# Rebalancing of the first attention phase between the scalar and vector engines: value-copy placement, deferred low-half split of Q and K, score scale folded into the exponential, and finer job pacing

A Trainium2 kernel in raw Bass, reviewed for correctness before it was run.

## The reference

~~~python
import numpy as np
import jax
import jax.numpy as jnp
def _softmax(x, axis=-1):
    return jax.nn.softmax(x, axis=axis)
def _gelu(x):
    return jax.nn.gelu(x, approximate=True)
def _silu(x):
    return jax.nn.silu(x)
def _sigmoid(x):
    return jax.nn.sigmoid(x)
def _layernorm(x, axis=-1, eps=1e-05):
    m = jnp.mean(x, axis=axis, keepdims=True)
    v = jnp.var(x, axis=axis, keepdims=True)
    return (x - m) / jnp.sqrt(v + eps)
def _scatter_add(tgt, idx, src, axis=0):
    return tgt.at[idx].add(src)
def _segment_sum(src, seg, n):
    return jax.ops.segment_sum(src, seg, n)
kernel_name = 'mk_hybrid_d1_jaxref_r4_891d67'
def setup_inputs(seed: int=0):
    np.random.seed(seed)
    _w = jnp.asarray
    def _L0_attn_a_setup():
        import jax, jax.numpy as jnp
        import numpy as np
        from math import log2, floor
        HEADS = 16
        DIM_HEAD = 64
        SCALE = DIM_HEAD ** (-0.5)
        def _get_slopes(heads):
            def pow2_slopes(n):
                start = 2 ** (-2 ** (-(log2(n) - 3)))
                return [start * start ** i for i in range(n)]
            if log2(heads).is_integer():
                return pow2_slopes(heads)
            c = 2 ** floor(log2(heads))
            return pow2_slopes(c) + pow2_slopes(2 * c)[0::2][:heads - c]
        key = jax.random.key(seed)
        k1, k2, k3 = jax.random.split(key, 3)
        b, n, dim = (2, 512, 256)
        inner = HEADS * DIM_HEAD
        x = jax.random.normal(k1, (b, n, dim), dtype=jnp.float32)
        w_qkv = jax.random.normal(k2, (dim, 3 * inner), dtype=jnp.float32) * dim ** (-0.5)
        w_out = jax.random.normal(k3, (inner, dim), dtype=jnp.float32) * inner ** (-0.5)
        b_out = jnp.zeros((dim,), dtype=jnp.float32)
        return {'x': x, 'w_qkv': w_qkv, 'w_out': w_out, 'b_out': b_out}
    _L0_attn_a_in = _L0_attn_a_setup()
    def _L0_attn_b_setup():
        import jax, jax.numpy as jnp
        import numpy as np
        INF_APPROX = 1e+30
        ROTARY_BASE = 10000.0
        D_HEAD = 128
        def _rope(x, base=ROTARY_BASE):
            _, length, _, width = x.shape
            half = width // 2
            positions = jnp.arange(length, dtype=x.dtype)
            dims = jnp.arange(half, dtype=x.dtype)
            ang_freqs = jnp.power(base, -dims / half)
            radians = positions[:, None] * ang_freqs[None, :]
            cos = jnp.cos(radians)[None, :, None, :]
            sin = jnp.sin(radians)[None, :, None, :]
            even, odd = jnp.split(x, 2, axis=-1)
            return jnp.concatenate([even * cos - odd * sin, even * sin + odd * cos], axis=-1)
        key = jax.random.key(seed)
        k1, k2, k3, k4, k5 = jax.random.split(key, 5)
        B, T, M, H, D = (2, 1024, 256, 8, 128)
        n_layer = 24
        x = jax.random.normal(k1, (B, T, M), dtype=jnp.float32)
        std_qkv = M ** (-0.5)
        std_o = (M * 2 * n_layer) ** (-0.5)
        w_aq = jnp.zeros((M, H, D), dtype=jnp.float32)
        w_ak = std_qkv * jax.random.normal(k3, (M, H, D), dtype=jnp.float32)
        w_av = std_qkv * jax.random.normal(k4, (M, H, D), dtype=jnp.float32)
        w_ao = std_o * jax.random.normal(k5, (H, D, M), dtype=jnp.float32)
        return {'x': x, 'w_aq': w_aq, 'w_ak': w_ak, 'w_av': w_av, 'w_ao': w_ao}
    _L0_attn_b_in = _L0_attn_b_setup()
    def _L0_ffn_setup():
        import jax, jax.numpy as jnp
        import numpy as np
        B, S, D = (2, 256, 256)
        E, K, I = (8, 2, 256)
        LIMIT = 7.0
        ALPHA = 1.702
        def _swiglu(t, limit):
            glu = jnp.minimum(t[..., ::2], limit)
            lin = jnp.clip(t[..., 1::2], -limit, limit)
            return glu * jax.nn.sigmoid(ALPHA * glu) * (lin + 1.0)
        key = jax.random.key(seed)
        k0, k1, k2, k3 = jax.random.split(key, 4)
        return {'x': jax.random.normal(k0, (B, S, D), jnp.float32), 'norm_w': jnp.ones((D,), jnp.float32), 'gate_w': jax.random.normal(k1, (E, D), jnp.float32) / np.sqrt(D).astype(np.float32), 'gate_b': jnp.zeros((E,), jnp.float32), 'mlp1_w': jax.random.normal(k2, (E, 2 * I, D), jnp.float32) / np.sqrt(D).astype(np.float32), 'mlp1_b': jnp.zeros((E, 2 * I), jnp.float32), 'mlp2_w': jax.random.normal(k3, (E, D, I), jnp.float32) / np.sqrt(I).astype(np.float32), 'mlp2_b': jnp.zeros((E, D), jnp.float32)}
    _L0_ffn_in = _L0_ffn_setup()
    _d = {'L0_attn_a_x': _L0_attn_a_in['x'], 'L0_attn_a_w_qkv': _L0_attn_a_in['w_qkv'], 'L0_attn_a_w_out': _L0_attn_a_in['w_out'], 'L0_attn_a_b_out': _L0_attn_a_in['b_out'], 'L0_attn_b_w_aq': _L0_attn_b_in['w_aq'], 'L0_attn_b_w_ak': _L0_attn_b_in['w_ak'], 'L0_attn_b_w_av': _L0_attn_b_in['w_av'], 'L0_attn_b_w_ao': _L0_attn_b_in['w_ao'], 'L0_ffn_norm_w': _L0_ffn_in['norm_w'], 'L0_ffn_gate_w': _L0_ffn_in['gate_w'], 'L0_ffn_gate_b': _L0_ffn_in['gate_b'], 'L0_ffn_mlp1_w': _L0_ffn_in['mlp1_w'], 'L0_ffn_mlp1_b': _L0_ffn_in['mlp1_b'], 'L0_ffn_mlp2_w': _L0_ffn_in['mlp2_w'], 'L0_ffn_mlp2_b': _L0_ffn_in['mlp2_b']}
    _x0 = _d['L0_attn_a_x']
    _d['L0_attn_a_x'] = jax.random.normal(jax.random.fold_in(jax.random.key(seed), 1), (8, 512, 256), dtype=_x0.dtype)
    del _x0
    return _d
def reference(L0_attn_a_x, L0_attn_a_w_qkv, L0_attn_a_w_out, L0_attn_a_b_out, L0_attn_b_w_aq, L0_attn_b_w_ak, L0_attn_b_w_av, L0_attn_b_w_ao, L0_ffn_norm_w, L0_ffn_gate_w, L0_ffn_gate_b, L0_ffn_mlp1_w, L0_ffn_mlp1_b, L0_ffn_mlp2_w, L0_ffn_mlp2_b):
    def _L0_attn_a_ref(x, w_qkv, w_out, b_out):
        import jax, jax.numpy as jnp
        import numpy as np
        from math import log2, floor
        HEADS = 16
        DIM_HEAD = 64
        SCALE = DIM_HEAD ** (-0.5)
        def _get_slopes(heads):
            def pow2_slopes(n):
                start = 2 ** (-2 ** (-(log2(n) - 3)))
                return [start * start ** i for i in range(n)]
            if log2(heads).is_integer():
                return pow2_slopes(heads)
            c = 2 ** floor(log2(heads))
            return pow2_slopes(c) + pow2_slopes(2 * c)[0::2][:heads - c]
        b, n, _ = x.shape
        qkv = x @ w_qkv
        q, k, v = jnp.split(qkv, 3, axis=-1)
        def to_heads(t):
            return t.reshape(b, n, HEADS, DIM_HEAD).transpose(0, 2, 1, 3)
        q, k, v = map(to_heads, (q, k, v))
        q = q * SCALE
        sim = jnp.einsum('bhid,bhjd->bhij', q, k)
        slopes = jnp.asarray(_get_slopes(HEADS), dtype=sim.dtype)[:, None, None]
        i = jnp.arange(n)
        rel = -jnp.abs(i[None, :] - i[:, None]).astype(sim.dtype)
        sim = sim + rel[None, :, :] * slopes
        causal = jnp.triu(jnp.ones((n, n), dtype=bool), 1)
        mask_value = -jnp.finfo(sim.dtype).max
        sim = jnp.where(causal, mask_value, sim)
        attn = jax.nn.softmax(sim, axis=-1)
        out = jnp.einsum('bhij,bhjd->bhid', attn, v)
        out = out.transpose(0, 2, 1, 3).reshape(b, n, HEADS * DIM_HEAD)
        return out @ w_out + b_out
    def _L0_attn_b_ref(x, w_aq, w_ak, w_av, w_ao):
        import jax, jax.numpy as jnp
        import numpy as np
        INF_APPROX = 1e+30
        ROTARY_BASE = 10000.0
        D_HEAD = 128
        def _rope(x, base=ROTARY_BASE):
            _, length, _, width = x.shape
            half = width // 2
            positions = jnp.arange(length, dtype=x.dtype)
            dims = jnp.arange(half, dtype=x.dtype)
            ang_freqs = jnp.power(base, -dims / half)
            radians = positions[:, None] * ang_freqs[None, :]
            cos = jnp.cos(radians)[None, :, None, :]
            sin = jnp.sin(radians)[None, :, None, :]
            even, odd = jnp.split(x, 2, axis=-1)
            return jnp.concatenate([even * cos - odd * sin, even * sin + odd * cos], axis=-1)
        B, T, M = x.shape
        q = jnp.einsum('btm,mhd->bthd', x, w_aq)
        k = jnp.einsum('btm,mhd->bthd', x, w_ak)
        v = jnp.einsum('btm,mhd->bthd', x, w_av)
        q = _rope(q)
        k = _rope(k)
        s = jnp.einsum('bihd,bjhd->bhij', q, k) / D_HEAD
        i = jnp.arange(T)[:, None]
        j = jnp.arange(T)[None, :]
        mask = (i < j).astype(x.dtype)[None, None, :, :]
        s = s - jnp.asarray(INF_APPROX, x.dtype) * mask
        p = jax.nn.softmax(s, axis=-1)
        o = jnp.einsum('bhij,bjhd->bihd', p, v)
        r = jnp.einsum('bihd,hdm->bim', o, w_ao)
        return r
    def _L0_ffn_ref(x, norm_w, gate_w, gate_b, mlp1_w, mlp1_b, mlp2_w, mlp2_b):
        import jax, jax.numpy as jnp
        import numpy as np
        B, S, D = (2, 256, 256)
        E, K, I = (8, 2, 256)
        LIMIT = 7.0
        ALPHA = 1.702
        def _swiglu(t, limit):
            glu = jnp.minimum(t[..., ::2], limit)
            lin = jnp.clip(t[..., 1::2], -limit, limit)
            return glu * jax.nn.sigmoid(ALPHA * glu) * (lin + 1.0)
        eps = jnp.finfo(x.dtype).eps
        h = x * jax.lax.rsqrt(jnp.mean(x * x, axis=-1, keepdims=True) + eps) * norm_w
        flat = h.reshape(-1, D)
        logits = flat @ gate_w.T + gate_b
        vals, idx = jax.lax.top_k(logits, K)
        wts = jax.nn.softmax(vals, axis=-1)
        t1 = jnp.einsum('td,efd->tef', flat, mlp1_w) + mlp1_b
        act = _swiglu(t1, LIMIT)
        y = jnp.einsum('tei,edi->ted', act, mlp2_w) + mlp2_b
        sel = jnp.take_along_axis(y, idx[:, :, None], axis=1)
        out = jnp.sum(sel * wts[:, :, None], axis=1).reshape(x.shape)
        return x + out
    x = L0_attn_a_x
    x = x + _L0_attn_a_ref(_layernorm(x, axis=-1), L0_attn_a_w_qkv, L0_attn_a_w_out, L0_attn_a_b_out)
    x = x + _L0_ffn_ref(_layernorm(x, axis=-1), L0_ffn_norm_w, L0_ffn_gate_w, L0_ffn_gate_b, L0_ffn_mlp1_w, L0_ffn_mlp1_b, L0_ffn_mlp2_w, L0_ffn_mlp2_b)
    x = x + _L0_attn_b_ref(_layernorm(x, axis=-1), L0_attn_b_w_aq, L0_attn_b_w_ak, L0_attn_b_w_av, L0_attn_b_w_ao)
    x = x + _L0_ffn_ref(_layernorm(x, axis=-1), L0_ffn_norm_w, L0_ffn_gate_w, L0_ffn_gate_b, L0_ffn_mlp1_w, L0_ffn_mlp1_b, L0_ffn_mlp2_w, L0_ffn_mlp2_b)
    return x
_drawn_inputs = setup_inputs
def setup_inputs(seed=0):
    import zlib
    import numpy as np
    out = dict(_drawn_inputs(seed))
    spreads = {'L0_attn_a_b_out': (0.0, 0.1),
     'L0_attn_b_w_aq': (0.0, 0.8),
     'L0_ffn_norm_w': (1.0, 0.2),
     'L0_ffn_gate_b': (0.0, 0.1),
     'L0_ffn_mlp1_b': (0.0, 0.1),
     'L0_ffn_mlp2_b': (0.0, 0.1)}
    factors = {'L0_attn_b_w_ak': 8.0}
    for name, (base, spread) in spreads.items():
        noise = np.random.default_rng([zlib.crc32(name.encode()), seed]).standard_normal(out[name].shape)
        drawn = base * np.exp(spread * noise) if base else spread * noise
        out[name] = jnp.asarray(drawn.astype(out[name].dtype))
    for name, factor in factors.items():
        out[name] = (out[name] * factor).astype(out[name].dtype)
    return out
~~~

## The kernel before

This version passed the check below.

Parts that the change does not touch are left out, as marked.

~~~python
from contextlib import ExitStack
from math import log2
import numpy as np
import concourse.bass as bass
from concourse import mybir
F32 = mybir.dt.float32
F32R = mybir.dt.float32r
I32 = mybir.dt.int32
U32 = mybir.dt.uint32
ALU = mybir.AluOpType
ACT = mybir.ActivationFunctionType
AX = mybir.AxisListType.X
NB, N, D = 8, 512, 256
TT = N // 128
NT = NB * TT
E, HID = 8, 256
NS = 2 * NT + E - 1
NSP = 72
WIDE = 1280
OFF = [0, 128, 384, 768]
PTO = [0, 512, 1024, 896]
LIMIT, ALPHA = 7.0, 1.702
C_ID, C_IOTA, C_TRI, C_P, C_TOK, C_I8 = 0, 128, 256, 384, 385, 417
C_N = 432
class Sem:
    def __init__(self, h, step):
        self.h, self.step, self.n = h, step, 0
    def tick(self):
        self.n += self.step
        return (self, self.n)
class Queue:
    def __init__(self):
        self.items, self.waited = [], {}
    def wait(self, *tokens):
        for t in tokens:
# ... lines 36 to 40 left out
            s, v = t
            if self.waited.get(id(s), 0) < v:
                self.waited[id(s)] = v
                self.items.append(lambda e, s=s, v=v: e.wait_ge(s.h, v))
    def go(self, fn, *tokens, sig=None):
        self.wait(*tokens)
# ... lines 47 to 49 left out
        t = sig.tick()
        self.items.append(lambda e: fn(e).then_inc(sig.h, sig.step))
        return t
    def play(self, e):
        for f in self.items:
            f(e)
def program(nc, T):
    ctx = ExitStack()
    PE, AC, DV, PO, SP = Queue(), Queue(), Queue(), Queue(), Queue()
    sems = {}
    def S(name, step=1):
        if name not in sems:
            sems[name] = Sem(ctx.enter_context(nc.semaphore(name)), step)
# ... lines 63 to 65 left out
    def dram(name, shape):
        return nc.dram_tensor(name, shape, F32).ap()
    with ctx:
        def sb(name, shape, dt=F32, c=ctx):
            return c.enter_context(nc.sbuf_tensor(name, shape, dt))
        bank = [ctx.enter_context(nc.psum_tensor(f"bank{i}", [128, 512], F32)) for i in range(8)]
# ... lines 72 to 91 left out
        WO = sb("WO", [128, 8, D])
# ... lines 93 to 134 left out
        def attention(ph, start, t_prev):
            A = ph == 0
            HU = 2 if A else 1
            KD = 64 if A else 128
            NU = NB * 8
# ... lines 140 to 142 left out
            with c:
                tab = b("tab", [128, 16, 512]) if A else b("tab", [128, 3, 512])
                X = b("X", [128, 2, TT, D])
# ... lines 146 to 149 left out
                V = b("V", [128, 2, TT, 512])
                NP = 3 if A else 2
                P = b("P", [128, NP, WIDE])
                PT = b("PT", [128, 2, WIDE])
                OT = b("OT", [128, 8, 512])
# ... lines 155 to 172 left out
                if A:
                    xl = xn
                else:
                    xl = b("xl", [128, TT, D])
                    rp = b("rp", [128, 2, 2, 512])
                    rf = b("rf", [128, 2, 512])
                    yg = b("yg", [128, 4, 2, D])
                jobs = []
                k0 = dma(X[:, 0], T["x"][0].rearrange("(t p) d -> p t d", p=128), "d_x0") if A else None
                if A:
                    for _ in split_weights(0, [OT[:, i] for i in range(8)], [None] * 8, None):
# ... lines 184 to 187 left out
                if start:
                    for q in (PE, AC, DV, PO):
                        q.wait(start)
                t_x, t_xT, xT_used = {}, {}, [None]
                t_q, t_v, qk_used, v_used = {}, {}, {}, {}
                p_ready, p_exp, p_used = {}, {}, {}
                pt_ready, pt_used, ot_used = {}, {}, {}
                bank_free = {i: None for i in range(8)}
                t_y, t_xpre = {}, {}
                B_Q, B_S, B_T, B_O, B_M = (0, 1), (2, 3), (4, 5), 6, 7
                cnt = {"s": 0, "t": 0}
                def tick(n=1):
                    while jobs and n:
                        n -= 1
                        if next(jobs[0], jobs) is jobs:
                            jobs.pop(0)
                def need(what, key):
                    while key not in what:
                        tick()
                def load_x(bt):
                    k = bt % 2
                    free = t_y.get(bt - 2)
                    if A and bt == 0:
                        t_x[bt] = k0
                        return
# ... lines 213 to 216 left out
                    tx = dma(X[:, k], prev[bt], f"d_x{k}", free)
                    for t in range(TT):
                        g = bt * TT + t
                        yield
                        a = DV.go(lambda e, k=k, t=t, g=g: e.scalar_tensor_tensor(
                            X[:, k, t], yg[:, t, 0], w1[:, g:g + 1], X[:, k, t], ALU.mult, ALU.add), tx, t_yg[g],
                            sig=S("v_cb"))
                        yg_free[t] = DV.go(lambda e, k=k, t=t, g=g: e.scalar_tensor_tensor(
                            X[:, k, t], yg[:, t, 1], w2[:, g:g + 1], X[:, k, t], ALU.mult, ALU.add), a, sig=S("v_cb"))
                    t_x[bt] = yg_free[TT - 1]
                t_yg, yg_free = {}, [None] * TT
                def gather_y(bt):
                    for t in range(TT):
                        g = bt * TT + t
                        for j in range(2):
                            t_yg[g] = PO.go(lambda e, t=t, j=j, g=g: e.indirect_dma_start(
                                yg[:, t, j, :], None, yD[0], bass.IndirectOffsetOnAxis(ap=dI[:, j, g:g + 1], axis=0)),
                                yg_free[t], t_prev, sig=S(f"d_yg{t}", 16))
                        yield
                def norm(src, dst, ready, free):
                    ts = None
                    for t in range(TT):
                        ts = DV.go(lambda e, t=t: e.bn_stats(st[:, t], src(t)), ready, sig=S("v_st"))
                        if t % 2:
                            yield
                    for t in range(TT):
                        ta = DV.go(lambda e, t=t: e.bn_aggr(mv[:, t], st[:, t]), ts, sig=S("v_ag"))
                    tp = PO.go(lambda e: e.tensor_scalar(ve[:], mv[:, :, 1], 1e-5, None, ALU.add), ta, sig=S("p_ve"))
                    tp = PO.go(lambda e: e.tensor_tensor(rstd[:], ve[:], mhalf[:], ALU.pow), tp, sig=S("p_rs"))
                    yield
                    yield
                    for t in range(TT):
                        tn = DV.go(lambda e, t=t: e.tensor_scalar(dst[:, t], src(t), mv[:, t, 0:1], rstd[:, t:t + 1],
                                                                  ALU.subtract, ALU.mult), tp, free, sig=S("v_xn"))
                        if t % 2:
                            yield
                    return tn
                t_xn, xn_used, xl_used = {}, [None], [None]
                def pre(bt):
                    k = bt % 2
                    tn = yield from norm(lambda t: X[:, k, t], xn, t_x[bt], xn_used[0])
                    t_xpre[bt] = tn
                    if A:
# ... lines 260 to 263 left out
                def transpose4(src, kc, ready):
                    for t in range(TT):
                        tp = PE.go(lambda e, t=t: e.transpose(bank[B_M][:, t * 128:(t + 1) * 128],
                                                             src[:, t, kc * 128:(kc + 1) * 128], ident),
                                   ready, bank_free[B_M], sig=S("m_tr") if t == TT - 1 else None)
                    return tp
                def xpose(bt, kc):
                    need(t_xn, bt)
                    tp = transpose4(xn, kc, t_xn[bt])
                    if kc == 1:
                        xn_used[0] = tp
                    a = AC.go(lambda e: e.copy(xTh[:, kc], bank[B_M][:]), tp, xT_used[0], sig=S("a_xT"))
                    v = DV.go(lambda e: e.tensor_tensor(xTl[:, kc], bank[B_M][:], xTh[:, kc].bitcast(F32),
                                                        ALU.subtract), a, xT_used[0], sig=S("v_xT"))
                    bank_free[B_M] = [v]
                    t_xT[bt] = [a, v]
                def mm3(out, lh, ll, rh, rl, first, last, sig, *tok):
                    PE.go(lambda e: e.matmul(out, lh, rh, start=first, stop=False), *tok)
                    PE.go(lambda e: e.matmul(out, lh, rl, start=False, stop=False))
                    return PE.go(lambda e: e.matmul(out, ll, rh, start=False, stop=last), sig=sig if last else None)
                def proj_v(u, ts4):
                    bt, p = divmod(u, 8)
                    g = u // 4
                    vk = g % 2
                    c0 = 2048 + (p // 4) * 512
                    for t in ts4:
                        bk = bank[B_Q[t % 2]]
                        ts = slice(t * 128, (t + 1) * 128)
                        for kc in range(2):
                            tp = mm3(bk[:], xTh[:, kc, ts], xTl[:, kc, ts], Wh[:, kc, c0:c0 + 512],
                                     Wl[:, kc, c0:c0 + 512], kc == 0, kc == 1, S("m_v"), wsplit[(ph, 4 + p // 4)], t_xT[bt],
                                     bank_free[B_Q[t % 2]])
                        a = AC.go(lambda e, t=t, bk=bk: e.copy(V[:, vk, t], bk[:]), tp, v_used.get(g - 2),
                                  sig=S("a_v"))
                        bank_free[B_Q[t % 2]] = [a]
                        t_v.setdefault(g, []).append(a)
                    xT_used[0] = tp
                def proj_qk(u, j):
                    bt, p = divmod(u, 8)
                    k = u % 2
                    H, L = ((Qh, Ql), (Kh, Kl))[j]
                    bk = bank[B_Q[j]]
                    c0 = j * 1024 + p * 128
                    for kc in range(2):
                        tp = mm3(bk[:], Wh[:, kc, c0:c0 + 128], Wl[:, kc, c0:c0 + 128], xTh[:, kc], xTl[:, kc],
                                 kc == 0, kc == 1, S("m_qk"), wsplit[(ph, 2 * j + p // 4)], t_xT[bt], bank_free[B_Q[j]])
                    xT_used[0] = tp
                    used = qk_used.get(u - 2)
                    t_q.setdefault(u, [])
                    if A:
                        sc = 0.125 if j == 0 else 1.0
                        a = AC.go(lambda e: e.activation(H[:, k], bk[:], ACT.Copy, scale=sc), tp, used, sig=S("a_qk"))
                        v = DV.go(lambda e: e.scalar_tensor_tensor(
                            L[:, k], bk[:], sc, H[:, k].bitcast(F32), ALU.mult, ALU.subtract), a, used, sig=S("v_qk"))
                        bank_free[B_Q[j]] = [v]
                        t_q[u] += [a, v]
                        return
                    rj = rp[:, j]
                    DV.go(lambda e: e.tensor_tensor(rj[:, 0], bk[:], tab[:, 1], ALU.mult), tp, rope_free[j], sig=S("v_rp"))
                    DV.go(lambda e: e.tensor_tensor(rj[0:64, 1], bk[64:128, :], tab[64:128, 2], ALU.mult), sig=S("v_rp"))
                    v = DV.go(lambda e: e.tensor_tensor(rj[64:128, 1], bk[0:64, :], tab[0:64, 2], ALU.mult),
                              sig=S("v_rp"))
                    bank_free[B_Q[j]] = [v]
                    g = PO.go(lambda e: e.tensor_tensor(rf[:, j], rj[:, 0], rj[:, 1], ALU.add), v, rf_free[j],
                              sig=S("p_rf"))
                    rope_free[j] = rope_done[j] = g
                def proj(u, early=lambda: None):
                    if u % 4 == 0:
                        early()
                        proj_v(u, range(TT))
                    proj_qk(u, 0)
                    if u % 4:
                        early()
                    proj_qk(u, 1)
                rope_done = [None, None]
                def rope_split(u):
                    k = u % 2
                    for j, (H, L) in enumerate(((Qh, Ql), (Kh, Kl))):
                        used = qk_used.get(u - 2)
                        a = AC.go(lambda e, H=H, j=j: e.copy(H[:, k], rf[:, j]), rope_done[j], used, sig=S("a_qk"))
                        l = PO.go(lambda e, H=H, L=L, j=j: e.tensor_tensor(
                            L[:, k], rf[:, j], H[:, k].bitcast(F32), ALU.subtract), a, used, sig=S("p_lo"))
                        rf_free[j] = [a, l]
                        t_q[u] += [a, l]
                rope_free, rf_free = [None, None], [None, None]
                def scores(h, between=()):
                    between = list(between)
                    u, hl = divmod(h, HU)
                    k = u % 2
                    r = slice(64 * hl, 64 * hl + 64) if A else slice(0, 128)
                    pb = h % NP
                    tb = tab[:, h % 16] if A else tab[:, 0]
                    for t in reversed(range(TT)):
                        s = B_S[cnt["s"] % 2]
                        cnt["s"] += 1
                        w = (t + 1) * 128
                        ts = slice(t * 128, w)
                        tp = mm3(bank[s][:, 0:w], Qh[r, k, ts], Ql[r, k, ts], Kh[r, k, 0:w], Kl[r, k, 0:w],
                                 True, True, S("m_s"), t_q[u], bank_free[s])
                        v = DV.go(lambda e, s=s, w=w, t=t: e.tensor_tensor_reduce(
                            out=P[:, pb, OFF[t]:OFF[t] + w], in0=bank[s][:, 0:w], in1=tb[:, 512 - w:512], scale=1.0,
                            scalar=-3e38, op0=ALU.add, op1=ALU.max, accum_out=mx[:, pb, t:t + 1]),
                            tp, t_tab, p_used.get(h - NP), sig=S("v_mx"))
                        bank_free[s] = [v]
                        if between:
                            between.pop(0)()
                        tick()
                    qk_used[u] = tp
                    sc = 1.0 if A else 1.0 / 128
                    t_nm[h] = DV.go(lambda e: e.tensor_scalar(nm[:, pb], mx[:, pb], -sc, None, ALU.mult), v, sig=S("v_nm"))
                t_nm = {}
                def exps(h):
                    pb = h % NP
                    sc = 1.0 if A else 1.0 / 128
                    for t in range(TT):
                        ps = P[:, pb, OFF[t]:OFF[t] + (t + 1) * 128]
                        a = AC.go(lambda e, ps=ps, t=t: e.activation(ps, ps, ACT.Exp, bias=nm[:, pb, t:t + 1], scale=sc,
                                                                     accum_out=rs[:, pb, t:t + 1]), t_nm[h], sig=S("a_exp"))
                    p_exp[h] = a
                def scale(h):
                    pb = h % NP
                    r = DV.go(lambda e: e.reciprocal(rc[:, pb], rs[:, pb]), p_exp[h], sig=S("v_rc"))
                    for t in range(TT):
                        ps = P[:, pb, OFF[t]:OFF[t] + (t + 1) * 128]
                        v = DV.go(lambda e, ps=ps, t=t: e.tensor_scalar(ps, ps, rc[:, pb, t:t + 1], None, ALU.mult),
                                  r, sig=S("v_sc"))
                    p_ready[h] = v
                def flip(h):
                    pb = h % NP
                    pt = h % 2
                    pt_ready[h] = []
                    def part(cs):
# ... lines 396 to 398 left out
                        for cc in cs:
                            for t in range(cc, TT):
                                lastone = cc == cs[-1] and t == TT - 1
                                tp = PE.go(lambda e, at=at, s=s, t=t, cc=cc: e.transpose(
                                    bank[s][:, at:at + 128], P[:, pb, OFF[t] + cc * 128:OFF[t] + cc * 128 + 128], ident),
                                    p_ready[h], bank_free[s], sig=S("m_t") if lastone else None)
                                at += 128
                        dst = PT[:, pt, PTO[cs[0]]:PTO[cs[0]] + at]
                        x = AC.go(lambda e: e.copy(dst, bank[s][:, 0:at]), tp, pt_used.get(h - 2), sig=S("a_pt"))
                        bank_free[s] = [x]
                        p_used[h] = tp
                        pt_ready[h].append(x)
                    return [lambda cs=cs: part(cs) for cs in ((0,), (1, 3), (2,))]
                def attend(u):
                    bt, p = divmod(u, 8)
                    g = u // 4
                    vk = g % 2
                    o = bank[B_O]
                    for cc in range(TT):
                        for hl in range(HU):
                            h = u * HU + hl
                            col = (u % 4) * 128 + hl * 64
                            w = 512 - cc * 128
                            out = o[64 * hl:64 * hl + 64, cc * 128:512] if A else o[:, cc * 128:512]
                            lastone = cc == TT - 1 and hl == HU - 1
                            tp = PE.go(lambda e, out=out, cc=cc, col=col, h=h, w=w: e.matmul(
                                out, V[:, vk, cc, col:col + KD], PT[:, h % 2, PTO[cc]:PTO[cc] + w],
                                start=cc == 0, stop=cc == TT - 1), pt_ready[h], t_v[g], bank_free[B_O],
                                sig=S("m_o") if lastone else None)
                    for hl in range(HU):
                        pt_used[u * HU + hl] = tp
                    if u % 4 == 3:
                        v_used[g] = tp
                    a = AC.go(lambda e: e.copy(OT[:, p], o[:]), tp, ot_used.get(bt - 1), sig=S("a_o"))
                    bank_free[B_O] = [a]
                    if p == 7:
                        t_ot[bt] = a
                t_ot = {}
                t_x1 = {}
                def outproj(bt, half):
                    k = bt % 2
                    for t2 in range(2):
                        t = half * 2 + t2
                        for ch in range(8):
                            tp = PE.go(lambda e, t=t, t2=t2, ch=ch: e.matmul(
                                bank[B_M][:, t2 * 256:t2 * 256 + 256], OT[:, ch, t * 128:(t + 1) * 128], WO[:, ch],
                                start=ch == 0, stop=ch == 7), t_ot[bt], t_wo, bank_free[B_M],
                                sig=S("m_y") if t2 == 1 and ch == 7 else None)
                    if half == 1:
                        ot_used[bt] = tp
                    add_x(bt, half, tp)
                def add_x(bt, half, tp):
                    k = bt % 2
                    v = DV.go(lambda e: e.tensor_tensor(X[:, k, 2 * half:2 * half + 2], bank[B_M][:].rearrange(
                        "p (t d) -> p t d", t=2), X[:, k, 2 * half:2 * half + 2], ALU.add), tp, t_xpre[bt], sig=S("v_x1"))
                    bank_free[B_M] = [v]
                    if half:
                        t_x1[bt] = v
                hold = {"hh": None, "xs": None, "xl": None, "hT": None, "lg": None}
                t_hh = {}
                def gate_norm(bt):
                    k = bt % 2
                    tn = yield from norm(lambda t: X[:, k, t], xl, t_x1[bt], (xn_used if A else xl_used)[0])
                    for t in range(TT):
                        ta = AC.go(lambda e, t=t: e.activation(xs[:, t], xl[:, t], ACT.Square,
                                                               accum_out=ss[:, t:t + 1]), tn, hold["xs"], sig=S("a_ss"))
                    tg = PO.go(lambda e: e.tensor_scalar(ve[:], ss[:], 1.0 / D, float(np.finfo(np.float32).eps),
                                                         ALU.mult, ALU.add), ta, sig=S("p_v2"))
                    tg = PO.go(lambda e: e.tensor_tensor(r2[:], ve[:], mhalf[:], ALU.pow), tg, sig=S("p_r2"))
                    yield
                    yield
                    yield
                    for t in range(TT):
                        th = DV.go(lambda e, t=t: e.scalar_tensor_tensor(hh[:, t], xl[:, t], r2[:, t:t + 1], nw[:],
                                                                         ALU.mult, ALU.mult), tg, hold["hh"], sig=S("v_h"))
                        if t % 2:
                            yield
                    tx = PO.go(lambda e: e.tensor_tensor(xs[:], X[:, k], xl[:], ALU.add), ta, tn, sig=S("p_xs"))
                    (xn_used if A else xl_used)[0] = [th, tx]
                    t_y[bt] = [tx]
                    dh = dma(hD[ph].rearrange("(b t p) d -> b p t d", p=128, t=TT)[bt], hh[:], "d_h", th)
# ... lines 480 to 483 left out
                t_hT = {}
                def gate_flip(bt, kc):
                    need(t_hh, bt)
                    tp = transpose4(hh, kc, t_hh[bt])
                    a = AC.go(lambda e: e.copy(hT[:, kc], bank[B_M][:]), tp, hold["hT"], sig=S("a_hT"))
                    bank_free[B_M] = [a]
                    t_hT[bt] = a
                    if kc == 1:
                        hold["hh"] = hold["hh"] + [tp]
                def gate_top(bt):
                    for t in range(TT):
                        for kc in range(2):
                            tp = PE.go(lambda e, t=t, kc=kc: e.matmul(
                                bank[B_M][:, t * E:(t + 1) * E], hT[:, kc, t * 128:(t + 1) * 128], gw[:, kc],
                                start=kc == 0, stop=kc == 1), t_hT[bt], bank_free[B_M],
                                sig=S("m_lg") if t == TT - 1 and kc == 1 else None)
                    hold["hT"] = tp
                    v = DV.go(lambda e: e.tensor_tensor(lg[:], bank[B_M][:, 0:TT * E].rearrange("p (t k) -> p t k", k=E),
                                                        gb[:].rearrange("p (a k) -> p a k", a=1).broadcast_to(
                                                            [128, TT, E]), ALU.add), tp, hold["lg"], sig=S("v_lg"))
                    bank_free[B_M] = [v]
                    jobs.append(top(bt, v))
                def top(bt, v):
                    yield
                    for t in range(TT):
                        v1 = DV.go(lambda e, t=t: e.max(v8[:, t], lg[:, t]), v, sig=S("v_m8"))
                    yield
                    for t in range(TT):
                        v2 = DV.go(lambda e, t=t: e.max_index(i8[:, t], v8[:, t], lg[:, t]), v1, sig=S("v_i8"))
                    yield
                    v2 = DV.go(lambda e: e.tensor_copy(if8[:], i8[:]), v2, sig=S("v_if"))
                    v3 = DV.go(lambda e: e.tensor_tensor(dv[:], v8[:, :, 1], v8[:, :, 0], ALU.subtract), v1, sig=S("v_dv"))
                    g0 = bt * TT
                    io = cst[:, C_I8:C_I8 + E].rearrange("p (a k) -> p a k", a=1).broadcast_to([128, TT, E])
                    for j, M in enumerate((M1, M2)):
                        m = DV.go(lambda e, j=j, M=M: e.tensor_tensor(
                            M[:, g0:g0 + TT], io, if8[:, :, j:j + 1].broadcast_to([128, TT, E]), ALU.is_equal),
                            v2, sig=S("v_M"))
                    a = AC.go(lambda e: e.activation(dv[:], dv[:], ACT.Exp), v3, sig=S("a_ev"))
                    yield
                    yield
                    v4 = DV.go(lambda e: e.tensor_scalar(w1[:, g0:g0 + TT], dv[:], 1.0, None, ALU.add), a, sig=S("v_w"))
                    v5 = DV.go(lambda e: e.reciprocal(w1[:, g0:g0 + TT], w1[:, g0:g0 + TT]), v4, sig=S("v_w"))
                    v6 = DV.go(lambda e: e.tensor_tensor(w2[:, g0:g0 + TT], w1[:, g0:g0 + TT], dv[:], ALU.mult), v5,
                               sig=S("v_w"))
                    hold["lg"] = v6
                    t_M[bt] = m
                t_M = {}
                if not A:
                    jobs.append(gather_y(0))
                jobs.append(load_x(0))
                jobs.append(pre(0))
                xpose(0, 0)
                xpose(0, 1)
                proj(0)
                if not A:
                    rope_split(0)
                for h in range(HU):
                    scores(h)
                    exps(h)
                proj(1)
                if not A:
                    rope_split(1)
                for h in range(HU):
                    scale(h)
                PF = 2 if A else 3
                for u in range(NU):
                    bt, p = divmod(u, 8)
                    nx = bt + 1 < NB
                    if A and p == 2 and nx:
                        jobs.append(load_x(bt + 1))
                    if not A and p == 0:
                        if bt >= 1:
                            outproj(bt - 1, 0)
                    for hl in range(HU):
                        h = u * HU + hl
                        n = h + HU
                        if n < NU * HU:
                            scores(n, flip(h))
                        else:
                            for f in flip(h):
                                f()
                        if not A and u >= 1 and u + 2 < NU:
                            rope_split(u + 2)
                        if n < NU * HU:
                            exps(n)
                        if A and HU <= n - 1 < NU * HU:
                            scale(n - 1)
                        if A and u + 2 < NU:
                            if u % 4 == 2:
                                proj_v(u + 2, (2 * hl, 2 * hl + 1))
                            proj_qk(u + 2, hl)
                        if A and p == 0 and bt >= 1:
                            outproj(bt - 1, hl)
                    if not A and p == 0 and bt >= 1:
                        outproj(bt - 1, 1)
                    if p == 0 and bt >= 1:
                        jobs.append(gate_norm(bt - 1))
                    if not A and p == 0 and nx:
                        if bt == 0:
                            jobs.append(gather_y(1))
                        jobs.append(load_x(bt + 1))
                        jobs.append(pre(bt + 1))
                    if bt >= 1 and p == PF:
                        gate_flip(bt - 1, 0)
                    if u == 0 and not A:
                        proj(2)
                        rope_split(2)
                    early = (lambda: scale(n)) if not A and n < NU * HU else (lambda: None)
                    if A:
                        pass
                    elif u + 3 < NU:
                        proj(u + 3, early)
                    else:
                        early()
                    if bt >= 1:
                        if p == PF:
                            gate_flip(bt - 1, 1)
                        elif p == PF + 1:
                            gate_top(bt - 1)
                    if A and p == 3 and nx:
                        jobs.append(pre(bt + 1))
                    if p == (5 if A else 4) and nx:
                        xpose(bt + 1, 0)
                    if u == (NU - 3 if A else NU - 4):
                        t_raw[ph] = load_raw(ph, xT_used[0])
                    tick()
                    attend(u)
                    tick()
                    if p == (5 if A else 4) and nx:
                        xpose(bt + 1, 1)
                    if not A and p == 5 and bt + 2 < NB:
                        jobs.append(gather_y(bt + 2))
                bt = NB - 1
                outproj(bt, 0)
                outproj(bt, 1)
                jobs.append(gate_norm(bt))
                gate_flip(bt, 0)
                gate_flip(bt, 1)
                gate_top(bt)
                need(t_M, bt)
# ... lines 625 to 627 left out
        def experts(ph, t_end, t_M, last):
# ... lines 629 to 631 left out
            with c:
# ... lines 633 to 635 left out
                BR = b("BR", [2, E * 768], F32R)
# ... lines 637 to 653 left out
                G = b("G", [128, 4, D])
# ... lines 655 to 660 left out
                AT = b("AT", [128, 2, 2, 128])
                Y = b("Y", [128, 2, D])
                for q in (PE, AC, DV, PO, SP):
                    q.wait(t_end)
                v = DV.go(lambda e: e.tensor_tensor(Ms[:], M1[:], M2[:], ALU.add), t_M, sig=S("r_v"))
# ... lines 666 to 672 left out
                for k in range(E):
                    vs = DV.go(lambda e, k=k: e.tensor_tensor_scan(inc[:, :, k], one[:], Tt[:, :, k], 0.0,
                                                                  ALU.mult, ALU.add), v, von, sig=S("r_v"))
                v1 = DV.go(lambda e: e.tensor_scalar(n8[:, 0], inc[:, NT - 1], 127.0, None, ALU.add), vs, sig=S("r_v"))
                v1 = DV.go(lambda e: e.tensor_copy(ni[:], n8[:, 0]), v1, sig=S("r_v"))
                v1 = DV.go(lambda e: e.tensor_single_scalar(ni[:], ni[:], 7, ALU.arith_shift_right), v1, sig=S("r_v"))
                v1 = DV.go(lambda e: e.tensor_copy(n8[:, 1], ni[:]), v1, sig=S("r_v"))
                v1 = DV.go(lambda e: e.tensor_tensor_scan(n8[:, 2], one[:, 0:E], n8[:, 1], 0.0, ALU.mult, ALU.add), v1,
                           sig=S("r_v"))
                t_inc = v1
                v1 = DV.go(lambda e: e.tensor_tensor(n8[:, 3], n8[:, 2], n8[:, 1], ALU.subtract), v1, sig=S("r_v"))
                v1 = DV.go(lambda e: e.tensor_scalar(n8[:, 3], n8[:, 3], 128.0, None, ALU.mult), v1, sig=S("r_v"))
                v2 = DV.go(lambda e: e.tensor_tensor(tmp[:], inc[:], Tt[:], ALU.subtract), vs, sig=S("r_v"))
# ... lines 686 to 823 left out
                for a in range(NS):
                    flip_a(a)
                    if a % 4 == 3:
                        next(more, None)
                    if a == 52 and not last:
                        wo_free[0] = dma(WO[:], T["wo"][1], "d_wo1")
                    if a + 3 < NS:
# ... lines 831 to 837 left out
                if last:
# ... lines 839 to 843 left out
                    for g in range(NT):
# ... lines 845 to 850 left out
                        x = DV.go(lambda e, s=s, g=g: e.scalar_tensor_tensor(
                            xr[:, s], yg[:, s, 0], w1[:, g:g + 1], xr[:, s], ALU.mult, ALU.add), tx, ty, sig=S("v_fin"))
                        x = DV.go(lambda e, s=s, g=g: e.scalar_tensor_tensor(
                            xr[:, s], yg[:, s, 1], w2[:, g:g + 1], xr[:, s], ALU.mult, ALU.add), x, sig=S("v_fin"))
                        o_free[s] = AC.go(lambda e, s=s, g=g: e.dma_start(outv[g], xr[:, s]), x, sig=S(f"d_out{s}", 16))
                    SP.wait(o_free)
                    AC.wait(o_free)
            ends = [(s, s.n) for n, s in sems.items() if s.n]
            return ends, t_yd
# ... lines 860 to 868 left out
        def _(e):
            AC.play(e)
        @block.vector
        def _(e):
# ... lines 873 to 876 left out
        @block.tensor
        def _(e):
            PE.play(e)
def constants():
    f = np.float32
    cst = np.zeros((128, C_N), f)
    p = np.arange(128)
    cst[:, C_ID:C_ID + 128] = np.eye(128)
    cst[:, C_IOTA:C_IOTA + 128] = p[None, :]
    cst[:, C_TRI:C_TRI + 128] = p[:, None] < p[None, :]
    cst[:, C_P] = p
    cst[:, C_TOK:C_TOK + NT] = np.arange(NT)[None, :] * 128 + p[:, None]
    cst[:, C_I8:C_I8 + 8] = np.arange(8)[None, :]
    start = 2 ** (-2 ** (-(log2(16) - 3)))
    slopes = np.array([start * start ** i for i in range(16)], f)
    c = np.arange(512)
    rel = -np.abs((c[None, :] - 384) - p[:, None]).astype(f)
    seen = (c[None, :] - 384) <= p[:, None]
    alibi = np.where(seen[None], rel[None] * slopes[:, None, None], f(-1e30)).astype(f)
    half = 64
    dims = np.arange(half, dtype=f)
    freq = np.power(f(10000.0), -dims / f(half)).astype(f)
    rad = np.arange(N, dtype=f)[:, None] * freq[None, :]
    cos, sin = np.cos(rad).astype(f).T, np.sin(rad).astype(f).T
    rope = np.zeros((128, 3, 512), f)
    rope[:, 0] = np.where(seen, f(0), f(-1e32))
    rope[:, 1] = np.concatenate([cos, cos])
    rope[:, 2] = np.concatenate([sin, -sin])
    return {"c_cst": cst, "c_alibi": np.ascontiguousarray(alibi.transpose(1, 0, 2)), "c_rope": rope}
def kernel(**inputs):
    import numpy as _np
    import concourse.bacc as _bacc
    from concourse import mybir as _mybir
    from concourse.bass_utils import run_bass_kernel_spmd as _run
    g = {k[3:]: _np.asarray(v) for k, v in inputs.items()}
    def rows(w):
        k = w.shape[0] // 128
# ... lines 914 to 932 left out
    for name, a in arrays.items():
        a = _np.ascontiguousarray(a)
        feed[f"in_{name}"] = a
        t[name] = nc.dram_tensor(f"in_{name}", a.shape, _mybir.dt.from_np(a.dtype), kind="ExternalInput").ap()
    t["out"] = nc.dram_tensor("out_0", (NB, N, D), F32, kind="ExternalOutput").ap()
# ... lines 938 to 944 left out
~~~

## The change

The change takes load off the scalar engine and smooths the vector engine's work. The V evacuation moves to the vector engine, and the 0.125 query scale moves into the exponential, with the ALiBi table multiplied by 8 to match. The low-half subtractions of Q and K go onto a list and are issued between the score reductions, so that they do not hold up the next head. The gather of expert outputs yields more often, and one gate transpose moves earlier, to spread the work evenly over the units.

~~~diff
--- before.py
+++ after.py
@@ -231,9 +231,11 @@
                         for j in range(2):
                             t_yg[g] = PO.go(lambda e, t=t, j=j, g=g: e.indirect_dma_start(
                                 yg[:, t, j, :], None, yD[0], bass.IndirectOffsetOnAxis(ap=dI[:, j, g:g + 1], axis=0)),
                                 yg_free[t], t_prev, sig=S(f"d_yg{t}", 16))
-                        yield
+                            yield
+                            if bt:
+                                yield
                 def norm(src, dst, ready, free):
                     ts = None
                     for t in range(TT):
                         ts = DV.go(lambda e, t=t: e.bn_stats(st[:, t], src(t)), ready, sig=S("v_st"))
@@ -292,10 +294,10 @@
                         for kc in range(2):
                             tp = mm3(bk[:], xTh[:, kc, ts], xTl[:, kc, ts], Wh[:, kc, c0:c0 + 512],
                                      Wl[:, kc, c0:c0 + 512], kc == 0, kc == 1, S("m_v"), wsplit[(ph, 4 + p // 4)], t_xT[bt],
                                      bank_free[B_Q[t % 2]])
-                        a = AC.go(lambda e, t=t, bk=bk: e.copy(V[:, vk, t], bk[:]), tp, v_used.get(g - 2),
-                                  sig=S("a_v"))
+                        a = DV.go(lambda e, t=t, bk=bk: e.tensor_copy(V[:, vk, t], bk[:]), tp, v_used.get(g - 2),
+                                  sig=S("v_v"))
                         bank_free[B_Q[t % 2]] = [a]
                         t_v.setdefault(g, []).append(a)
                     xT_used[0] = tp
                 def proj_qk(u, j):
@@ -310,14 +312,15 @@
                     xT_used[0] = tp
                     used = qk_used.get(u - 2)
                     t_q.setdefault(u, [])
                     if A:
-                        sc = 0.125 if j == 0 else 1.0
-                        a = AC.go(lambda e: e.activation(H[:, k], bk[:], ACT.Copy, scale=sc), tp, used, sig=S("a_qk"))
-                        v = DV.go(lambda e: e.scalar_tensor_tensor(
-                            L[:, k], bk[:], sc, H[:, k].bitcast(F32), ALU.mult, ALU.subtract), a, used, sig=S("v_qk"))
-                        bank_free[B_Q[j]] = [v]
-                        t_q[u] += [a, v]
+                        a = AC.go(lambda e: e.copy(H[:, k], bk[:]), tp, used, sig=S("a_qk"))
+                        def low():
+                            v = DV.go(lambda e: e.tensor_tensor(L[:, k], bk[:], H[:, k].bitcast(F32), ALU.subtract), a,
+                                      used, sig=S("v_qk"))
+                            bank_free[B_Q[j]] = [v]
+                            t_q[u].extend([a, v])
+                        lows.append(low)
                         return
                     rj = rp[:, j]
                     DV.go(lambda e: e.tensor_tensor(rj[:, 0], bk[:], tab[:, 1], ALU.mult), tp, rope_free[j], sig=S("v_rp"))
                     DV.go(lambda e: e.tensor_tensor(rj[0:64, 1], bk[64:128, :], tab[64:128, 2], ALU.mult), sig=S("v_rp"))
@@ -364,18 +367,20 @@
                             out=P[:, pb, OFF[t]:OFF[t] + w], in0=bank[s][:, 0:w], in1=tb[:, 512 - w:512], scale=1.0,
                             scalar=-3e38, op0=ALU.add, op1=ALU.max, accum_out=mx[:, pb, t:t + 1]),
                             tp, t_tab, p_used.get(h - NP), sig=S("v_mx"))
                         bank_free[s] = [v]
+                        if lows and h > 1:
+                            lows.pop(0)()
                         if between:
                             between.pop(0)()
                         tick()
                     qk_used[u] = tp
-                    sc = 1.0 if A else 1.0 / 128
+                    sc = 0.125 if A else 1.0 / 128
                     t_nm[h] = DV.go(lambda e: e.tensor_scalar(nm[:, pb], mx[:, pb], -sc, None, ALU.mult), v, sig=S("v_nm"))
-                t_nm = {}
+                t_nm, lows = {}, []
                 def exps(h):
                     pb = h % NP
-                    sc = 1.0 if A else 1.0 / 128
+                    sc = 0.125 if A else 1.0 / 128
                     for t in range(TT):
                         ps = P[:, pb, OFF[t]:OFF[t] + (t + 1) * 128]
                         a = AC.go(lambda e, ps=ps, t=t: e.activation(ps, ps, ACT.Exp, bias=nm[:, pb, t:t + 1], scale=sc,
                                                                      accum_out=rs[:, pb, t:t + 1]), t_nm[h], sig=S("a_exp"))
@@ -537,12 +542,16 @@
                 xpose(0, 1)
                 proj(0)
                 if not A:
                     rope_split(0)
+                while lows:
+                    lows.pop(0)()
                 for h in range(HU):
                     scores(h)
                     exps(h)
                 proj(1)
+                while lows:
+                    lows.pop(0)()
                 if not A:
                     rope_split(1)
                 for h in range(HU):
                     scale(h)
@@ -574,8 +583,10 @@
                                 proj_v(u + 2, (2 * hl, 2 * hl + 1))
                             proj_qk(u + 2, hl)
                         if A and p == 0 and bt >= 1:
                             outproj(bt - 1, hl)
+                        if A and p == PF and bt >= 1 and hl == 0:
+                            gate_flip(bt - 1, 0)
                     if not A and p == 0 and bt >= 1:
                         outproj(bt - 1, 1)
                     if p == 0 and bt >= 1:
                         jobs.append(gate_norm(bt - 1))
@@ -583,9 +594,9 @@
                         if bt == 0:
                             jobs.append(gather_y(1))
                         jobs.append(load_x(bt + 1))
                         jobs.append(pre(bt + 1))
-                    if bt >= 1 and p == PF:
+                    if not A and bt >= 1 and p == PF:
                         gate_flip(bt - 1, 0)
                     if u == 0 and not A:
                         proj(2)
                         rope_split(2)
@@ -602,8 +613,10 @@
                         elif p == PF + 1:
                             gate_top(bt - 1)
                     if A and p == 3 and nx:
                         jobs.append(pre(bt + 1))
+                    if not A:
+                        tick()
                     if p == (5 if A else 4) and nx:
                         xpose(bt + 1, 0)
                     if u == (NU - 3 if A else NU - 4):
                         t_raw[ph] = load_raw(ph, xT_used[0])
@@ -891,9 +904,9 @@
     slopes = np.array([start * start ** i for i in range(16)], f)
     c = np.arange(512)
     rel = -np.abs((c[None, :] - 384) - p[:, None]).astype(f)
     seen = (c[None, :] - 384) <= p[:, None]
-    alibi = np.where(seen[None], rel[None] * slopes[:, None, None], f(-1e30)).astype(f)
+    alibi = np.where(seen[None], rel[None] * slopes[:, None, None] * f(8), f(-1e30)).astype(f)
     half = 64
     dims = np.arange(half, dtype=f)
     freq = np.power(f(10000.0), -dims / f(half)).astype(f)
     rad = np.arange(N, dtype=f)[:, None] * freq[None, :]
~~~

## The check

The check is the build for the chip, then a run in the instruction-level simulator with its race detector on. The run must end, and the outputs must be finite and agree with the reference within bounds. The ways it can end:

A. it passes
B. a data race: two accesses to the same memory (SBUF, PSUM or DRAM) that nothing orders, a PSUM bank conflict among them
C. a semaphore race: a wait that different increments can meet, or an increment or clear that is not ordered with a wait and can change what the wait sees
D. deadlock or hang: instructions wait on each other for ever, whether the build finds the cycle, the simulator stops, or the run times out
E. NaN or inf turns up in an output or on the way
F. wrong values: finite, but they differ from the reference by more than the check allows
G. a read of memory that was never written or still holds another tile's data, or an access out of bounds
H. the build refuses the kernel: no space, an operand or instruction that the hardware rules do not allow, or a check of the builder such as low-precision accumulation
I. the chip stops the program with an error

## The review, before the run

**Why token order matters.** `Queue.go` places its waits when the code is traced, from the tokens that exist at that moment. Every token comes from an earlier call, so a cycle of waits is not possible. The danger is a token stored later than the consumer that needs it. `low()` now stores two such tokens late: `bank_free[B_Q[j]]` and the additions to `t_q[u]`.

**Bank reuse, B_Q.** Each `scores` call pops at least one pending low before the next `proj_v` or `proj_qk`. At most one low is pending in the steady state, and the prologue drains the list with `while lows`. Both Q/K banks are therefore released before PE writes them again. Safe.

**`t_q`, the place that deserves the least trust.** In phase A, loop trip U issues `proj_qk(u + 2, hl)`: Q of unit U+2 at hl=0 and K of unit U+2 at hl=1. `scores(n)` has n = 2U+hl+2, which is unit U+1.

- Trip 0, hl=0: `proj_qk(2, 0)` leaves Q's low pending.
- Trip 0, hl=1: `scores(3)` pops it, so `t_q[2]` = [Q copy, Q low]. Then `proj_qk(2, 1)` queues the copy into `Kh[:, 0]` on AC and leaves K's low pending.
- `attend(0)` follows. Nothing drains `lows`.
- Trip 1, hl=0: `scores(4, flip(2))` has h=4, hence unit 2. Its first pass, t=3, calls `mm3(... Kh[r, k, 0:w], Kl[r, k, 0:w] ... t_q[u], bank_free[s])`. Only after that mm3 and its reduction does `lows.pop(0)()` run.

At that mm3, `t_q[2]` holds only Q's two tokens. PE therefore reads all 512 columns of `Kh[0:64, 0]` with no wait on the AC copy that writes them.

A transitive order does not exist either. `attend(0)` waits on `pt_ready`, whose AC copies were issued before the K copy, and on `t_v`, now a DV token from the prologue. `bank_free[s]` is a DV reduction from `scores(3)`. The next AC event that PE waits for and that follows the K copy is a PT copy or `a_o`, both after this mm3. At p=5 the second `xpose` happens to supply an order through `B_M`, but the first units have nothing like it.

`Kl` is wrong in another way. Its write sits on DV behind the reduction that waits for this same mm3. The read is thus ordered before the write and sees unit 0's low half. That gives finite stale values rather than a race. The passes t=2, 1, 0 wait correctly, since `t_q` has by then been extended.

The old code extended `t_q[u]` inside `proj_qk`, so both K tokens were present. The fault repeats for most units; the unordered `Kh` read comes first.

**Checked and found safe.**
- - V copy on DV: `t_v` and `bank_free` carry the new `v_v` token, and the copy still waits for `v_used.get(g - 2)`. PSUM to SBUF fp32 on the vector engine is legal.
- `gather_y`: `jobs` is FIFO, so `load_x` reads `t_yg[g]` only after both gathers are issued, and it waits for the sum of both increments on `d_yg{t}`. `yg_free` is set by the earlier `load_x`.
- `gate_flip(bt - 1, 0)` moved into hl==0: `gate_norm` is already in `jobs`, and `B_M` is chained by `bank_free`.
- Numerics: unscaled scores plus 8·alibi, then `-0.125*mx` and exp scale 0.125, equal the old form. The -1e30 mask still gives zero.
- The prologue's `while lows` covers units 0 and 1. The extra phase-B `tick()` only advances jobs.
- Low subtraction: one PSUM input, all operands starting at partition 0.

The race detector should report the unordered PE read of `Kh` against the AC write. Without that report, stale `Kl` would remain as a numeric error.

A 4%, B 86%, C 1%, D 1%, E 1%, F 5%, G 1%, H 1%, I 0%

Forecast: B

## The result

The version failed with a data race.

~~~text
RaceCondition: Single-core race (core 0)
WRITE(q2_0) without proper synchronization with prior op READ(q2_0) which is PE instruction #147, but this WRITE is only synchronized with PE instructions through #136.
Prior Instruction I-16739 :  PE Matmult out=[dt.float32@bank2_set:[[512, 128], [1, 512]]] in=[dt.float32r@q2_0_set:[[1024, 64], [1, 512]], dt.float32r@q1_0_set+384:[[1024, 64], [1, 128]]] start_tensor_calc=False stop_tensor_calc=True tile_size=(64, 128) tile_position=(0, 0)  update:S[m_s]++1
Current Instruction I-782 : ACT TensorCopy wait:S[m_qk]>=6 out=[dt.float32r@q2_0_set:[[1024, 128], [1, 512]]] in=[dt.float32@bank1_set:[[512, 128], [1, 512]]]  update:S[a_qk]++1
~~~

## The repair

A later version passed the same check. Against the failing version:

~~~diff
--- before.py
+++ after.py
@@ -545,49 +545,54 @@
                     rope_split(0)
                 while lows:
                     lows.pop(0)()
                 for h in range(HU):
                     scores(h)
                     exps(h)
                 proj(1)
                 while lows:
                     lows.pop(0)()
+                if A:
+                    proj_qk(2, 0)
                 if not A:
                     rope_split(1)
                 for h in range(HU):
                     scale(h)
                 PF = 2 if A else 3
                 for u in range(NU):
                     bt, p = divmod(u, 8)
                     nx = bt + 1 < NB
                     if A and p == 2 and nx:
                         jobs.append(load_x(bt + 1))
                     if not A and p == 0:
                         if bt >= 1:
                             outproj(bt - 1, 0)
                     for hl in range(HU):
                         h = u * HU + hl
                         n = h + HU
+                        more = [lambda: xpose(bt + 1, 1)] if A and p == 5 and hl == 1 and nx else []
                         if n < NU * HU:
-                            scores(n, flip(h))
+                            scores(n, flip(h) + more)
                         else:
                             for f in flip(h):
                                 f()
                         if not A and u >= 1 and u + 2 < NU:
                             rope_split(u + 2)
                         if n < NU * HU:
                             exps(n)
                         if A and HU <= n - 1 < NU * HU:
                             scale(n - 1)
-                        if A and u + 2 < NU:
-                            if u % 4 == 2:
-                                proj_v(u + 2, (2 * hl, 2 * hl + 1))
-                            proj_qk(u + 2, hl)
+                        if A and u % 4 == 2 and u + 2 < NU:
+                            proj_v(u + 2, (2 * hl, 2 * hl + 1))
+                        if A and u + 2 + hl < NU:
+                            proj_qk(u + 2 + hl, 1 - hl)
+                        if A and p == 5 and hl == 0 and nx:
+                            xpose(bt + 1, 0)
                         if A and p == 0 and bt >= 1:
                             outproj(bt - 1, hl)
                         if A and p == PF and bt >= 1 and hl == 0:
                             gate_flip(bt - 1, 0)
                     if not A and p == 0 and bt >= 1:
                         outproj(bt - 1, 1)
                     if p == 0 and bt >= 1:
                         jobs.append(gate_norm(bt - 1))
                     if not A and p == 0 and nx:
@@ -606,30 +611,30 @@
                     elif u + 3 < NU:
                         proj(u + 3, early)
                     else:
                         early()
                     if bt >= 1:
                         if p == PF:
                             gate_flip(bt - 1, 1)
                         elif p == PF + 1:
                             gate_top(bt - 1)
-                    if A and p == 3 and nx:
+                    if A and p == 2 and nx:
                         jobs.append(pre(bt + 1))
                     if not A:
                         tick()
-                    if p == (5 if A else 4) and nx:
+                    if not A and p == 4 and nx:
                         xpose(bt + 1, 0)
                     if u == (NU - 3 if A else NU - 4):
                         t_raw[ph] = load_raw(ph, xT_used[0])
                     tick()
                     attend(u)
                     tick()
-                    if p == (5 if A else 4) and nx:
+                    if not A and p == 4 and nx:
                         xpose(bt + 1, 1)
                     if not A and p == 5 and bt + 2 < NB:
                         jobs.append(gather_y(bt + 2))
                 bt = NB - 1
                 outproj(bt, 0)
                 outproj(bt, 1)
                 jobs.append(gate_norm(bt))
                 gate_flip(bt, 0)
                 gate_flip(bt, 1)
~~~

## Which parts matter

Each of these was run through the same check:

- the repair without its part at lines 615 to 615 (from `if A and p == 3 and nx:`) of the failing version: passed the check
- the repair without its part at lines 619 to 619 (from `if p == (5 if A else 4) and nx:`) of the failing version: passed the check
- the repair without its part at lines 626 to 626 (from `if p == (5 if A else 4) and nx:`) of the failing version: passed the check
- only the part of the repair at lines 581 to 584 (from `if A and u + 2 < NU:`) of the failing version: gave wrong values ("output 0 (8, 512, 256): relative error 1.845e-01 (under 2e-2 is asked for); farthest at (6, 270, 78): -3.9032249450683594 for 2.7634384632110596")
- the repair without its part at lines 554 to 554 (from `if not A:`) of the failing version: gave wrong values ("output 0 (8, 512, 256): relative error 6.835e-02 (under 2e-2 is asked for); farthest at (0, 461, 180): -0.29478687047958374 for 5.870227813720703")
- the repair without its part at lines 570 to 571 (from `if n < NU * HU:`) of the failing version: gave wrong values ("output 0 (8, 512, 256): relative error 4.565e-01 (under 2e-2 is asked for); farthest at (5, 206, 103): 4.382747173309326 for -6.966993808746338")

## Why

**The cause.** Three pieces of code combine.

- `low()` runs `t_q[u].extend([a, v])`, so the tokens of a Q or K copy reach `t_q[u]` only when the low is popped. The AC copy itself is queued earlier, inside `proj_qk`.
- The pop stands in `scores`, after the `mm3` and the reduction: `if lows and h > 1: lows.pop(0)()`.
- `proj_qk(u + 2, hl)` issues K at hl=1, with no `scores` call between it and the next trip's `scores` for that same unit.

Unit 2 shows it. `proj_qk(2, 1)` at the end of trip 0 queues the copy into `Kh[:, 0]` and leaves its low pending. In trip 1, `scores(4, flip(2))` takes unit 2 and passes `t_q[2]` to `mm3` while it holds only Q's tokens. K's tokens arrive one pass too late.

**How the message comes about.** Count the PE instructions in the visible code.

- Prologue: 8 transposes, 24 for `proj_v`, 12 for `proj_qk` of unit 0, 24 for `scores(0)` and `scores(1)`, 12 for `proj(1)`. That is 80.
- Trip 0: 22 for `scores(2, flip(0))`, 6 for `proj_qk(2, 0)`, 22 for `scores(3, flip(1))`, 6 for `proj_qk(2, 1)`. That is #136, and it is the sixth tick of `m_qk`, matching `wait:S[m_qk]>=6`.
- `attend(0)` adds 8, to #144. Pass t=3 of `scores(4)` is #145 to #147.

#147 is the third product of that `mm3`, `Ql` against `Kh`: `stop_tensor_calc=True`, bank2, column offset 384, 64 partitions. The write is the `Kh` copy of unit 2, ordered only behind #136.

In the AC queue that copy stands behind the four exponentials of `exps(3)`, and PE waits on none of them. PE read the buffer first, hence a write after an unordered read. The matrix product had already used unit 0's keys.

**The second defect.** `Kl` is written on DV after the reduction that waits for this `mm3`. That is an ordered stale read, so no race detector would report it.

**What repairs it.** The part at 581 to 584 shifts the schedule: K of unit u+2 at hl=0, Q of unit u+3 at hl=1. `scores` at hl=1 then pops K's low, so `t_q` holds both pairs before the unit's first `mm3`. Run alone, this part gave wrong values and no race report.

Two other parts make the shift correct.

- Line 554 adds `proj_qk(2, 0)` to the prologue, since no trip issues unit 2's Q any longer. Without it the error was 6.835e-02, farthest in batch 0, where unit 2 lies.
- Lines 570 to 571 place `xpose(bt + 1, 1)` before the earlier Q projection of the next batch. Without them phase A never calls it after batch 0, and the error was 4.565e-01.

This is a cure: PE now waits on the real producers, and the values pass. The parts at 615, 619 and 626 are each dispensable: an earlier `pre`, and the removal of second `xpose` calls in phase A. Dropping all three together was not run.

**Smaller repairs, not run.** Draining `lows` before each unit's first `scores` should cure both defects. Putting only `a` into `t_q[u]` at once would remove the reported race but leave `Kl` stale.

**Not settled.** The run stopped at the first report, so how many units were hit was not observed. The count assumes that the lines left out add no PE instruction before #147; the exact fit supports this.

## On a chip

Yes, by the code. The overview "Trainium Architecture — The Big Picture" says engines run in parallel and synchronise only through semaphores, so PE may read `Kh` before, during or after the AC write, and the `Kl` read precedes its write whatever the timing. The result would be wrong scores without any error; no chip run is shown, and how far the stale `Kl` alone would move the output was not measured.

## The review in hindsight

The forecast was right, and so were the place and the pair of accesses. The deciding step was to list what `t_q[2]` contains at the moment `scores(4, flip(2))` calls `mm3`, instead of asking only whether every low is eventually popped: "At that mm3, `t_q[2]` holds only Q's two tokens."

The second useful step was the search for a transitive order through `attend(0)`, the PT copies and `bank_free[s]`, which closed the way out. The instruction numbers in the tool's message fit this trip exactly. Naming the ordered stale read of `Kl` as a separate defect was also sound by the code, though the run ended before it could show in an output.

The claim that the fault repeats for most units follows from the schedule but was not observed. No real flaw shows in the reasoning.

## What to carry to other kernels

When a change defers work onto a list, and the deferred function also records completion tokens, compare the place where the list is popped with the first consumer of those tokens. A pop inside the consumer's own loop, after its first use, is one pass too late. Check separately the buffers that a queue happens to order: a read ordered before its write gives stale values and no race report. When a repair moves a producer one step earlier, add the missing first instance before the loop and move that producer's own inputs as well; the runs without those parts gave wrong values.
